# Single-head attention layer followed by a direction-ordered convolutional feed-forward layer

A Trainium2 kernel in raw Bass, and a series of changes to it. Each change is traced through the code, then its result is given.

For each of eight images of 4096 pixels and 192 channels, the kernel projects queries, keys and values in chunks of 512 tokens, runs attention with a true row maximum, and then runs a feed-forward layer whose scan direction is loaded at run time. PE computes one set of scores for the maxima, which the vector engine reduces, and a second set that ACT exponentiates; query tiles for the first set are loaded by the sync queue into slots of `QC`, six in advance of each image and then four in rotation. The pool engine handles normalisation statistics and weighted products. In the feed-forward, ACT and the vector engine share a three-tap convolution over two slots of `HB` and `T`, while PE already computes maxima scores for the next image. Every cross-engine order is a counted semaphore, several of which PE raises at the start so that first waits pass.

## The inputs

The reference program's inputs, by name, type and shape:

~~~text
x: float32 [8, 64, 64, 192]
L0_conv_w_q: float32 [192, 24]
L0_conv_w_k: float32 [192, 24]
L0_conv_w_v: float32 [192, 24]
L0_conv_w_o: float32 [24, 192]
L0_conv_gamma: float32 []
L1_conv_norm_w: float32 [192]
L1_conv_norm_b: float32 [192]
L1_conv_sel_w1: float32 [16, 4]
L1_conv_sel_b1: float32 [16]
L1_conv_sel_w2: float32 [4, 16]
L1_conv_sel_b2: float32 [4]
L1_conv_fc1_w: float32 [384, 192]
L1_conv_fc1_b: float32 [384]
L1_conv_conv_w: float32 [384, 1, 3]
L1_conv_conv_b: float32 [384]
L1_conv_fc2_w: float32 [192, 384]
L1_conv_fc2_b: float32 [192]
~~~

## The kernel

This version passes the check below. Parts that the changes do not touch are left out, as marked.

~~~python
import concourse.bass as bass
from concourse import mybir
from contextlib import ExitStack
F32 = mybir.dt.float32
F32R = mybir.dt.float32r
I32 = mybir.dt.int32
ALU = mybir.AluOpType
ACT = mybir.ActivationFunctionType
AX = mybir.AxisListType
P = 128
B, HH, WW, C = 8, 64, 64, 192
L = HH * WW
HC = C // 2
D = C // 8
DIN = 2 * C
M1 = DIN // P
CH = 512
NCH = L // CH
TC = CH // P
NT = L // P
G = 32
WARM = 4
RW = CH // WW
NQ = NT // WARM
PS_SLOTS = 8
LN_EPS = 1e-5
OW = C + 1
QT = 4
FIRST = TC + 2
AHEAD = FIRST * QT
PAIRS = NT * QT
N_STEPS = 15
N_SETUP = 7 + M1 + 2 + 2 + 1
N_DIR = 17
def conv_seq_two_layers(nc, x, wqkv, wo, gamma, nwb, nwc, nbc, nb0, sw1, sb1, sw2, sb2,
                        fc1, fc1b, cw, cb, fc2, fc2b, consts, out):
    ctx = ExitStack()
    with ctx:
        def sb(name, shape, dt=F32):
            return ctx.enter_context(nc.sbuf_tensor(name, shape, dt))
        def sem(name):
            return ctx.enter_context(nc.semaphore(name))
# ... lines 43 to 46 left out
        WQKV = sb("WQKV", [HC, 2, 3 * G])
        WO = sb("WO", [P, OW])
        gam = sb("gam", [P, 1])
        NWB = sb("NWB", [P, C])
        NWC = sb("NWC", [HC, 2])
        NBC = sb("NBC", [HC, 2])
# ... lines 53 to 55 left out
        CW = sb("CW", [P, M1, 3])
        CB = sb("CB", [P, M1])
# ... lines 58 to 63 left out
        RANK = sb("RANK", [1, 4])
        nbm = sb("nbm", [P, 1])
        XL = sb("XL", [P, 2, TC, C])
        XTC = sb("XTC", [HC, 2, 2, CH])
        QA = sb("QA", [P, L], F32R)
        KA = sb("KA", [P, L], F32R)
        VT = sb("VT", [G, 2, CH])
        V = sb("V", [P, NT, G])
        QC = sb("QC", [P, FIRST * P], F32R)
        MP = sb("MP", [P, FIRST, QT])
        NM = sb("NM", [P, TC])
        PE_ = sb("PE_", [P, PS_SLOTS, CH])
        PVS = sb("PVS", [P, CH])
        XR = sb("XR", [P, TC, C])
        RS = sb("RS", [P, 2])
        X1 = sb("X1", [P, NT, C])
        ST = sb("ST", [P, TC, 6])
        CST = sb("CST", [P, 5, TC])
        TMP = sb("TMP", [P, 6, TC])
        nmr = sb("nmr", [P, TC])
        rstd = sb("rstd", [P, TC])
        XN = sb("XN", [P, TC, C])
        GW = sb("GW", [P, TC, C])
        GS = sb("GS", [P, NT])
        GG = sb("GG", [P, NT])
        DV = sb("DV", [P, NT])
        SA = sb("SA", [P, 2])
        XNT = sb("XNT", [HC, 2, L])
        HB = sb("HB", [P, 2, M1, CH + 2])
        T = sb("T", [P, 2, M1, CH])
        SC = sb("SC", [1, 4])
        HID = sb("HID", [1, 16])
        LG = sb("LG", [1, 4, 16])
        LO = sb("LO", [1, 4])
        MX = sb("MX", [1, 1])
        EQ = sb("EQ", [1, 4])
        DF = sb("DF", [1, 1])
        DI = sb("DI", [1, 1], I32)
        PS = ctx.enter_context(nc.psum_tensor("PS", [P, 8, CH], F32))
# ... lines 103 to 169 left out
        NW = len(loads)
        def score_bank(j, t):
            return (4, 5, 0, 1)[t % 4] if isinstance(j, int) and j == NCH - 1 else 4 + t % 2
        def ahead_bank(quarter, k):
            return (0, 2, 0, 6, 0, 6)[k] if isinstance(quarter, int) and quarter == 0 else 0
        def carry(engine):
            engine.sem_inc(carried, 1)
        @block.sync
        def _(sp):
            for dst, src in loads:
                sp.dma_start(dst, src).then_inc(wload, 16)
            def chunk_of(tensor, b, c):
                return tensor[bass.ds(b, 1), :, bass.ds(c * TC, TC), :].rearrange("a p i c -> (a p) i c")
            def load_x(n, c):
                sp.wait_ge(xt_done, n * NCH + (c + 1))
                carry(sp)
                sp.dma_start(XL[:, c % 2], chunk_of(x_t, n, c)).then_inc(xl_loaded[c % 2], 16)
            def copy_parts(n, i):
                sp.wait_ge(low_done, n * NCH + (2 * i + 4))
                carry(sp)
                cols = slice(i * 2 * CH, (i + 1) * 2 * CH)
                for dst, g, s in ((QA, 1, 0), (QA, 3, 2), (KA, 2, 0), (KA, 3, 1)):
                    sp.dma_start(dst[g * G:(g + 1) * G, cols].bitcast(F32),
                                 dst[s * G:(s + 1) * G, cols].bitcast(F32)).then_inc(parts_copied[i], 16)
            def first_tiles(n):
                sp.wait_ge(parts_copied[0], n * 64 + 64)
                sp.dma_start(QC[:, :].bitcast(F32), QA[:, 0:FIRST * P].bitcast(F32)).then_inc(first_loaded, 16)
            def prepare(n):
                for c in range(2, NCH):
                    load_x(n, c)
                    if c % 2 == 0 and c >= 4:
                        copy_parts(n, c // 2 - 2)
                    if c == 5:
                        first_tiles(n)
                for i in (NCH // 2 - 2, NCH // 2 - 1):
                    copy_parts(n, i)
            def load_query(tile, k, tiles=1):
                sp.dma_start(QC[:, k * P:(k + tiles) * P].bitcast(F32),
                             QA[:, bass.ds(tile * P, tiles * P)].bitcast(F32)).then_inc(qt_loaded[k], 16)
            def first_window(b):
                sp.wait_ge(s1_done, b * PAIRS + AHEAD)
                for t in range(FIRST, FIRST + 4):
                    load_query(t, t % 4)
            def residual(b, j):
                sp.wait_ge(x1_ready, b * (2 * NCH) + j * 2 + 2)
                sp.dma_start(XR[:, :, :], chunk_of(x_t, b, j)).then_inc(xr_loaded, 16)
            def attend(b, j, tiles):
                for k in range(tiles):
                    sp.wait_ge(s1_done, b * PAIRS + j * (4 * QT) + (AHEAD + (k + 1) * QT))
                    load_query(j * 4 + (FIRST + 4 + k), (FIRST + k) % 4)
                    if k == 1:
                        residual(b, j)
                if tiles < 2:
                    residual(b, j)
            def attention(b):
                with sp.Fori(0, NCH - 3) as j:
                    attend(b, j, 4)
                attend(b, NCH - 3, 2)
                attend(b, NCH - 2, 0)
                attend(b, NCH - 1, 0)
            def store(b, c):
                sp.wait_ge(out_ready, b * NCH + c + 2)
                sp.dma_start(chunk_of(out_t, b, c), X1[:, bass.ds(c * TC, TC), :]).then_inc(stored, 16)
            load_x(0, 0)
            load_x(0, 1)
            prepare(0)
            first_window(0)
# ... lines 237 to 251 left out
        def _(pool):
# ... lines 253 to 259 left out
            def statistics(b, c):
                n = b * (NCH * N_STEPS) + c * N_STEPS
                step = [0]
                def op(*parts):
                    for out, x, y, how in parts:
                        step[0] += 1
                        pool.tensor_tensor(out, x, y, how).then_inc(pool_step, 1)
                    pool.wait_ge(pool_step, n + step[0])
                pool.wait_ge(bn_done, b * (2 * NCH) + c * 2 + 2)
                pool.wait_ge(xn_ready, b * NT + c * TC + 1)
                msum, mdiff, vsum, a, y, w = (TMP[:, k, :] for k in range(6))
                op((mdiff, ST[:, :, 1], ST[:, :, 4], ALU.subtract), (vsum, ST[:, :, 2], ST[:, :, 5], ALU.add))
# ... lines 272 to 281 left out
            def weigh(b, c):
                pool.wait_ge(xn_ready, b * NT + c * TC + (TC + 1))
                pool.wait_ge(gs_ready, b * NCH + c + 1)
                pool.tensor_tensor(GW[:, :, :], XN[:, :, :], NWB[:, :].unsqueeze(1).broadcast_to([P, TC, C]),
                                   ALU.mult).then_inc(gw_ready, 1)
                xv = X1[:, bass.ds(c * TC, TC), :]
                pool.tensor_tensor(xv, xv, B2[:, :].unsqueeze(1).broadcast_to([P, TC, C]), ALU.add).then_inc(x1b_ready, 1)
            def attention(b):
                with pool.Fori(0, NCH - 1) as c:
                    statistics(b, c)
                    weigh(b, c)
# ... lines 293 to 300 left out
        def _(act):
# ... lines 302 to 306 left out
            def copy_xt(n, c):
                act.wait_ge(xt_done, n * NCH + (c + 3))
                act.wait_ge(proj_done, n * NCH + (c + 1))
                nc.scalar.activation(XTC[:, c % 2, 0, :], PS[0:HC, 2 * (c % 2), :], ACT.Copy).then_inc(xtc_a, 1)
            def high_parts(n, c):
                act.wait_ge(proj_done, n * NCH + (c + 3))
                cols = slice(c * CH, (c + 1) * CH)
                nc.scalar.activation(VT[:, c % 2, :], PS[2 * G:3 * G, 4 + c % 2, :], ACT.Copy)
                nc.scalar.activation(QA[0:G, cols], PS[0:G, 4 + c % 2, :], ACT.Copy)
                nc.scalar.activation(KA[G:2 * G, cols], PS[G:2 * G, 4 + c % 2, :], ACT.Copy).then_inc(high_done, 1)
            def copy_sums(b, j):
                act.wait_ge(pv_done, b * (NCH * NQ) + j * NQ + (NQ + 2))
                act.wait_ge(o_done, b * (2 * NCH) + j * 2 + 2)
                nc.scalar.activation(PVS[:, :], PS[:, 6, :], ACT.Copy).then_inc(pvs_ready, 1)
            def copy_xnt(b, c, k):
                act.wait_ge(xnt_done, b * (2 * NCH) + c * 2 + (k + 3))
                nc.scalar.activation(XNT[:, k, bass.ds(c * CH, CH)], PS[0:HC, 7, :], ACT.Copy).then_inc(xnt_a, 1)
            def normalise(b, j, t):
                if t == 0:
                    act.wait_ge(rstd_ready, b * NCH + j + 2)
                    act.wait_ge(xnt_done, b * (2 * NCH) + j * 2 + 2)
                    act.wait_ge(gw_ready, b * NCH + j + 1)
                nc.scalar.activation(XN[:, t, :], X1[:, bass.ds(j * TC + t, 1), :].rearrange("p a c -> p (a c)"),
                                     ACT.Identity, bias=nmr[:, t:t + 1], scale=rstd[:, t:t + 1]).then_inc(xn_ready, 1)
            def turn(b, n):
                if b is not None:
                    copy_sums(b, NCH - 1)
                if n is not None:
                    copy_xt(n, 0)
                for c in range(NCH):
                    if n is not None:
                        if c < NCH - 1:
                            copy_xt(n, c + 1)
                        high_parts(n, c)
                    if b is not None:
                        if c == 3:
                            for t in range(TC):
                                normalise(b, NCH - 1, t)
                        if c in (4, 5):
                            copy_xnt(b, NCH - 1, c - 4)
            def maximum_row(b, j):
                act.wait_ge(mrow_done, b * NCH + j + 1)
                nc.scalar.activation(QA[0:1, bass.ds(j * CH, CH)], PS[0:1, 7, :], ACT.Copy).then_inc(qm_ready, 1)
            def attend(b, j, with_max, with_out):
                for t in range(NT):
                    if t % WARM == 0:
                        act.wait_ge(pv_done, b * (NCH * NQ) + j * NQ + (t // WARM + 1))
                    act.wait_ge(s2_done, b * (NCH * NT) + j * NT + (t + 1))
                    nc.scalar.activation(PE_[:, t % PS_SLOTS, :], PS[:, score_bank(j, t), :], ACT.Exp).then_inc(exp_done, 1)
                    if with_out:
                        if t == 3:
                            copy_sums(b, j - 1)
                        if t in (17, 19, 21, 23):
                            normalise(b, j - 1, (t - 17) // 2)
                        if t in (26, 30):
                            copy_xnt(b, j - 1, 0 if t == 26 else 1)
                    if with_max and t == 22:
                        maximum_row(b, j + 1)
            def attention(b):
                maximum_row(b, 0)
                attend(b, 0, True, False)
                with act.Fori(1, NCH - 1) as j:
                    attend(b, j, True, True)
                attend(b, NCH - 1, False, True)
            def hidden_chunk(b, c, s):
                act.wait_ge(conv_done, b * NCH + c + 1)
                for m in range(M1):
                    act.wait_ge(fc1_done, b * (NCH * M1) + c * M1 + (m + 1))
                    nc.scalar.activation(HB[:, s, m, 1:CH + 1], PS[:, 3 + m, :], ACT.Identity,
                                         bias=FB1[:, m:m + 1]).then_inc(h_ready, 1)
            def middle_tap(b, c, s):
                act.wait_ge(fc2_done, b * (2 * NCH) + c * 2 + 2)
                act.wait_ge(h_ready, b * (NCH * M1) + c * M1 + 2 * M1)
                for m in range(M1):
                    ins = nc.scalar.activation(T[:, s, m, :], HB[:, s, m, 1:CH + 1], ACT.Identity,
                                               bias=CB[:, m:m + 1], scale=CW[:, m, 1:2])
                ins.then_inc(mid_ready, 1)
            def gelu(b, c, s):
                act.wait_ge(conv_done, b * NCH + c + 3)
                nc.scalar.activation(T[:, s], T[:, s], ACT.Gelu).then_inc(gelu_done, 1)
            def feed_forward(b):
                hidden_chunk(b, 0, 0)
                middle_tap(b, 0, 0)
                hidden_chunk(b, 1, 1)
                with act.Fori(0, NCH // 2 - 1) as i:
                    for u in range(2):
                        gelu(b, i * 2 + u, u)
                        middle_tap(b, i * 2 + (u + 1), 1 - u)
                        hidden_chunk(b, i * 2 + (u + 2), u)
                gelu(b, NCH - 2, 0)
                middle_tap(b, NCH - 1, 1)
                gelu(b, NCH - 1, 1)
            turn(None, 0)
            with act.Fori(0, B - 1) as b:
                attention(b)
                turn(b, b + 1)
                feed_forward(b)
            attention(B - 1)
            turn(B - 1, None)
            feed_forward(B - 1)
        @block.vector
        def _(dve):
# ... lines 409 to 418 left out
            def copy_xt(n, c):
                dve.wait_ge(xt_done, n * NCH + (c + 3))
                dve.wait_ge(proj_done, n * NCH + (c + 1))
                nc.vector.tensor_copy(XTC[:, c % 2, 1, :], PS[0:HC, 2 * (c % 2) + 1, :]).then_inc(xtc_v, 1)
            def low_parts(n, c):
                cols = slice(c * CH, (c + 1) * CH)
                dve.wait_ge(high_done, n * NCH + (c + 1))
                nc.vector.tensor_tensor(QA[2 * G:3 * G, cols], PS[0:G, 4 + c % 2, :], QA[0:G, cols].bitcast(F32),
                                        ALU.subtract)
                nc.vector.scalar_tensor_tensor(KA[0:G, cols], PS[G:2 * G, 4 + c % 2, :], ident[G:2 * G, G:G + 1],
                                               KA[G:2 * G, cols].bitcast(F32), ALU.add, ALU.subtract).then_inc(low_done, 1)
            def copy_v(n, c):
                dve.wait_ge(vt_done, n * NCH + (c + 1))
                nc.vector.tensor_copy(V[:, c * TC:(c + 1) * TC, 0:D],
                                      PS[:, 6, 0:TC * G].rearrange("p (t e) -> p t e", e=G)[:, :, 0:D]).then_inc(v_ready, 1)
            def take_max(b, unit, tile, quarter, bank):
                dve.wait_ge(s1_done, b * PAIRS + unit + 1)
                if isinstance(quarter, int):
                    where = MP[:, tile, quarter:quarter + 1]
                else:
                    where = MP[:, tile, bass.ds(quarter, 1)]
                nc.vector.tensor_reduce(where, PS[:, bank:bank + 2, :], AX.XY, ALU.max).then_inc(max_done, 1)
            def join_max(b, j, units):
                dve.wait_ge(max_done, b * PAIRS + units + 2)
                nc.vector.tensor_reduce(NM[:, :], MP[:, 0:TC, :], AX.X, ALU.max, negate=True).then_inc(nm_ready, 1)
            def add_layer0(b, j, h):
                n = b * (2 * NCH) + j * 2
                if h == 0:
                    dve.wait_ge(xr_loaded, b * (16 * NCH) + j * 16 + 16)
                    dve.wait_ge(stored, b * (16 * NCH) + 16)
                dve.wait_ge(o_done, n + (h + 3))
                ov = PS[:, 7, 0:2 * OW].rearrange("p (t c) -> p t c", c=OW)
                nc.vector.reciprocal(RS[:, :], ov[:, :, C]).then_inc(rs_ready, 1)
                dve.wait_ge(rs_ready, n + (h + 1))
                for t in range(2):
                    ins = nc.vector.scalar_tensor_tensor(
                        X1[:, bass.ds(j * TC + (2 * h + t), 1), :].rearrange("p a c -> p (a c)"),
                        ov[:, t, 0:C], RS[:, t:t + 1], XR[:, 2 * h + t, :], ALU.mult, ALU.add)
                ins.then_inc(x1_ready, 1)
            def token_statistics(b, j, h):
                if h == 0:
                    dve.wait_ge(rstd_ready, b * NCH + j + 1)
                dve.wait_ge(x1_ready, b * (2 * NCH) + j * 2 + (h + 3))
                carry(dve)
                for t in range(2):
                    ins = nc.vector.bn_stats(ST[:, 2 * h + t, :],
                                             X1[:, bass.ds(j * TC + (2 * h + t), 1), :].rearrange("p a c -> p (a c)"))
                ins.then_inc(bn_done, 1)
            def sum_weighted(b, j):
                dve.wait_ge(gw_ready, b * NCH + j + 2)
                nc.vector.tensor_reduce(GS[:, bass.ds(j * TC, TC)], GW[:, :, :], AX.X, ALU.add).then_inc(gs_ready, 1)
            def attend(b, j, units, with_out):
                for u in range(max(units, 1)):
                    if u < units:
                        take_max(b, j * (4 * QT) + (AHEAD + u), (u // QT + FIRST) % 4, u % QT, 2 * (u % 2))
                    if with_out:
                        if u == 2 or units == 0:
                            add_layer0(b, j - 1, 0)
                        if u == 3 or units == 0:
                            token_statistics(b, j - 1, 0)
                        if u == 4 or units == 0:
                            add_layer0(b, j - 1, 1)
                        if u == 5 or units == 0:
                            token_statistics(b, j - 1, 1)
                    if u == 2 * QT - 1:
                        join_max(b, j + 1, j * (4 * QT) + (AHEAD + 2 * QT))
                        dve.wait_ge(nm_ready, b * NCH + j + 2)
                    if with_out and (u == min(14, units - 1) or units == 0):
                        sum_weighted(b, j - 1)
            def attention(b):
                attend(b, 0, 4 * QT, False)
                with dve.Fori(1, NCH - 2) as j:
                    attend(b, j, 4 * QT, True)
                attend(b, NCH - 2, 2 * QT, True)
                attend(b, NCH - 1, 0, True)
            step = [0]
            def link(b, ins):
                step[0] += 1
                ins.then_inc(dir_step, 1)
                dve.wait_ge(dir_step, b * N_DIR + step[0])
            def gradient_input(b):
                dve.wait_ge(gs_ready, b * NCH + (NCH + 1))
                nc.vector.tensor_scalar(GG[:, :], GS[:, :], 1.0 / C, nbm[:, 0:1], ALU.mult, ALU.add).then_inc(g_ready, 1)
            def gradient_sums(b):
                step[0] = 0
                dve.wait_ge(diff_done, b + 1)
                link(b, nc.vector.tensor_copy(DV[:, :], PS[:, 7, NT:2 * NT]))
                link(b, nc.vector.tensor_tensor(DV[:, 0:NT - 1], PS[:, 7, NT + 1:2 * NT], DV[:, 0:NT - 1], ALU.subtract))
                link(b, nc.vector.tensor_reduce(SA[:, 0:1], PS[:, 7, 0:NT], AX.X, ALU.add, apply_absolute_value=True))
                link(b, nc.vector.tensor_reduce(SA[:, 1:2], DV[:, 0:NT - 1], AX.X, ALU.add, apply_absolute_value=True))
                dve.sem_inc(sa_ready, 1)
# ... lines 510 to 529 left out
            def turn(b, n):
                if n is not None:
                    copy_xt(n, 0)
                for c in range(NCH):
                    if n is not None:
                        if c < NCH - 1:
                            copy_xt(n, c + 1)
                        low_parts(n, c)
                        if c >= 1:
                            copy_v(n, c - 1)
                    if b is not None:
                        if c in (0, 1):
                            add_layer0(b, NCH - 1, c)
                            token_statistics(b, NCH - 1, c)
                        if c == 5:
                            sum_weighted(b, NCH - 1)
                            gradient_input(b)
                        if c == 6:
                            gradient_sums(b)
                        if c == 7:
                            choose_direction(b)
                if n is not None:
                    copy_v(n, NCH - 1)
            def halos(b, c, s):
                dve.wait_ge(h_ready, b * (NCH * M1) + c * M1 + 2 * M1)
                nc.vector.tensor_copy(HB[:, 1 - s, :, CH + 1:CH + 2], HB[:, s, :, 1:2])
                nc.vector.tensor_copy(HB[:, s, :, 0:1], HB[:, 1 - s, :, CH:CH + 1]).then_inc(halo, 1)
                dve.wait_ge(halo, b * (NCH + 1) + c + 1)
            def first_tap(b, c, s):
                dve.wait_ge(mid_ready, b * NCH + c + 1)
                for m in range(M1):
                    ins = nc.vector.scalar_tensor_tensor(T[:, s, m, :], HB[:, s, m, 0:CH], CW[:, m, 0:1], T[:, s, m, :],
                                                         ALU.mult, ALU.add)
                ins.then_inc(tap, 1)
            def last_tap(b, c, s):
                dve.wait_ge(tap, b * NCH + c + 1)
                for m in range(M1):
                    ins = nc.vector.scalar_tensor_tensor(T[:, s, m, :], HB[:, s, m, 2:CH + 2], CW[:, m, 2:3], T[:, s, m, :],
                                                         ALU.mult, ALU.add)
                ins.then_inc(conv_done, 1)
            def add_layer1(b, c):
                dve.wait_ge(x1b_ready, b * NCH + c + 1)
                for h in range(2):
                    dve.wait_ge(fc2_done, b * (2 * NCH) + c * 2 + (h + 5))
                    xv = X1[:, bass.ds(c * TC + 2 * h, 2), :]
                    ins = nc.vector.tensor_tensor(xv, PS[:, 6 + h, 0:2 * C].rearrange("p (t c) -> p t c", c=C), xv, ALU.add)
                ins.then_inc(out_ready, 1)
            def ahead(n, quarter, tiles):
                if n is not None:
                    for k in tiles:
                        take_max(n, quarter * FIRST + k, k, quarter, ahead_bank(quarter, k))
            def end_ahead(n):
                if n is not None:
                    join_max(n, 0, AHEAD)
                    dve.wait_ge(nm_ready, n * NCH + 1)
                    nc.vector.tensor_copy(MP[:, 0:FIRST - TC, :], MP[:, TC:FIRST, :]).then_inc(early_moved, 1)
                    dve.wait_ge(early_moved, n + 1)
            def feed_forward(b, n):
                nc.vector.memset(HB[:, 0, :, 0:1], 0.0).then_inc(halo, 1)
                ahead(n, 0, range(FIRST))
                halos(b, 1, 1)
                first_tap(b, 0, 0)
                last_tap(b, 0, 0)
                with dve.Fori(0, NCH // 2 - 1) as i:
                    for u in range(2):
                        ahead(n, i + 1, (3 * u,))
                        halos(b, i * 2 + (u + 2), u)
                        first_tap(b, i * 2 + (u + 1), 1 - u)
                        ahead(n, i + 1, (3 * u + 1,))
                        last_tap(b, i * 2 + (u + 1), 1 - u)
                        ahead(n, i + 1, (3 * u + 2,))
                        add_layer1(b, i * 2 + u)
                end_ahead(n)
                nc.vector.memset(HB[:, 1, :, CH + 1:CH + 2], 0.0).then_inc(halo, 1)
                dve.wait_ge(halo, b * (NCH + 1) + NCH + 1)
                first_tap(b, NCH - 1, 1)
                last_tap(b, NCH - 1, 1)
                add_layer1(b, NCH - 2)
                add_layer1(b, NCH - 1)
            turn(None, 0)
            for q in range(QT):
                ahead(0, q, range(FIRST))
            end_ahead(0)
            with dve.Fori(0, B - 1) as b:
                attention(b)
                turn(b, b + 1)
                feed_forward(b, b + 1)
            attention(B - 1)
# ... lines 618 to 620 left out
        def _(pe):
# ... lines 622 to 628 left out
            for s, count in ((xt_done, 2), (xtc_a, 2), (xtc_v, 2), (proj_done, 2), (low_done, 2), (v_ready, 1),
                             (max_done, 2), (exp_done, 2), (pv_done, 2), (pvs_ready, 1), (o_done, 2), (x1_ready, 2),
                             (rstd_ready, 1), (xn_ready, 1), (gw_ready, 1), (gs_ready, 1), (xnt_done, 2), (h_ready, M1),
                             (conv_done, 2), (fc2_done, 4), (out_ready, 1), (stored, 16)):
                pe.sem_inc(s, count)
            def transpose_x(n, c):
                u = c % 2
                pe.wait_ge(xl_loaded[u], n * (8 * NCH) + (c // 2 + 1) * 16)
                pe.wait_ge(xtc_a, n * NCH + (c + 1))
                pe.wait_ge(xtc_v, n * NCH + (c + 1))
                for t in range(TC):
                    for k in range(2):
                        ins = nc.tensor.transpose(PS[0:HC, 2 * u + k, t * P:(t + 1) * P],
                                                  XL[:, u, t, k * HC:(k + 1) * HC], ident[:, :])
                ins.then_inc(xt_done, 1)
            def project(n, c):
                u = c % 2
                pe.wait_ge(low_done, n * NCH + (c + 1))
                pe.wait_ge(xtc_a, n * NCH + (c + 3))
                pe.wait_ge(xtc_v, n * NCH + (c + 3))
                for k in range(2):
                    ins = nc.tensor.matmul(PS[0:3 * G, 4 + u, :], WQKV[:, k, :], XTC[:, u, k, :],
                                           start=(k == 0), stop=(k == 1))
                ins.then_inc(proj_done, 1)
            def v_by_key(n, c):
                pe.wait_ge(high_done, n * NCH + (c + 1))
                pe.wait_ge(v_ready, n * NCH + (c + 1))
                for t in range(TC):
                    ins = nc.tensor.matmul(PS[:, 6, t * G:(t + 1) * G], VT[:, c % 2, t * P:(t + 1) * P],
                                           ident[0:G, 0:G], start=True, stop=True)
                ins.then_inc(vt_done, 1)
            def scores_for_max(b, unit, slot, quarter, bank, free):
                pe.wait_ge(max_done, b * PAIRS + unit + free)
                for h in range(2):
                    if isinstance(quarter, int):
                        keys = KA[:, (2 * quarter + h) * CH:(2 * quarter + h + 1) * CH]
                    else:
                        keys = KA[:, bass.ds(quarter * (2 * CH) + h * CH, CH)]
                    ins = nc.tensor.matmul(PS[:, bank + h, :], QC[:, slot * P:(slot + 1) * P], keys, start=True, stop=True)
                ins.then_inc(s1_done, 1)
            def scores_ahead(n, quarter, tiles):
                for k in tiles:
                    scores_for_max(n, quarter * FIRST + k, k, quarter, ahead_bank(quarter, k),
                                   1 if isinstance(quarter, int) and quarter == 0 else 2)
            def maximum_row(b, j):
                pe.wait_ge(nm_ready, b * NCH + j + 1)
                for t in range(TC):
                    ins = nc.tensor.transpose(PS[0:1, 7, t * P:(t + 1) * P], NM[:, t:t + 1], ident[:, :])
                ins.then_inc(mrow_done, 1)
            def output_projection(b, j, h):
                if h == 0:
                    pe.wait_ge(pvs_ready, b * NCH + j + 2)
                    pe.wait_ge(xnt_a, b * (2 * NCH) + j * 2)
                pe.wait_ge(x1_ready, b * (2 * NCH) + j * 2 + (h + 2))
                for t in range(2):
                    ins = nc.tensor.matmul(PS[:, 7, t * OW:(t + 1) * OW], PVS[:, (2 * h + t) * P:(2 * h + t + 1) * P],
                                           WO[:, :], start=True, stop=True)
                ins.then_inc(o_done, 1)
            def transpose_xn(b, j, k):
                if k == 0:
                    pe.wait_ge(x1_ready, b * (2 * NCH) + j * 2 + 4)
                    if isinstance(j, int):
                        pe.wait_ge(qm_ready, b * NCH + NCH)
                    else:
                        pe.wait_ge(qm_ready, b * NCH + j + 3)
                    pe.wait_ge(xn_ready, b * NT + j * TC + (TC + 1))
                else:
                    pe.wait_ge(xnt_a, b * (2 * NCH) + j * 2 + 1)
                for t in range(TC):
                    ins = nc.tensor.transpose(PS[0:HC, 7, t * P:(t + 1) * P], XN[:, t, k * HC:(k + 1) * HC], ident[:, :])
                ins.then_inc(xnt_done, 1)
            def sums_quad(b, j, q):
                pe.wait_ge(exp_done, b * (NCH * NT) + j * NT + (WARM * q + WARM + 2))
                if q == 0:
                    pe.wait_ge(pvs_ready, b * NCH + j + 1)
                for g in range(WARM):
                    t = WARM * q + g
                    ins = nc.tensor.matmul(PS[g * G:(g + 1) * G, 6, :], V[:, t, :], PE_[:, t % PS_SLOTS, :],
                                           start=(q == 0), stop=(q == NQ - 1))
                ins.then_inc(pv_done, 1)
            def attend(b, j, units, with_out):
                pe.wait_ge(qm_ready, b * NCH + j + 1)
                def maxima(u):
                    if u < units:
                        slot = (u // QT + FIRST) % 4
                        if u % QT == 0:
                            pe.wait_ge(qt_loaded[slot], b * (16 * len(range(FIRST + u // QT, NT, 4))) + j * 16 + 16)
                        scores_for_max(b, j * (4 * QT) + (AHEAD + u), slot, u % QT, 2 * (u % 2), 1)
                for q in range(NQ):
                    for g in range(WARM):
                        t = WARM * q + g
                        if units or t < 2:
                            pe.wait_ge(exp_done, b * (NCH * NT) + j * NT + (t + 1))
                        elif t < 4:
                            pe.wait_ge(max_done, b * PAIRS + (PAIRS + 2))
                        else:
                            pe.wait_ge(exp_done, b * (NCH * NT) + j * NT + (t - 1))
                        nc.tensor.matmul(PS[:, score_bank(j, t), :], KA[:, t * P:(t + 1) * P], QA[:, bass.ds(j * CH, CH)],
                                         start=True, stop=True).then_inc(s2_done, 1)
                        if g == 1:
                            maxima(2 * q)
                            if with_out and q in (1, 2):
                                output_projection(b, j - 1, q - 1)
                            if q == 5 and units:
                                if with_out:
                                    pe.wait_ge(x1_ready, b * (2 * NCH) + j * 2 + 2)
                                maximum_row(b, j + 1)
                            if with_out and q in (6, 7):
                                transpose_xn(b, j - 1, q - 6)
                            maxima(2 * q + 1)
                    if q >= 1:
                        sums_quad(b, j, q - 1)
                    elif with_out:
                        sums_quad(b, j - 1, NQ - 1)
            def attention(b):
                pe.wait_ge(v_ready, b * NCH + (NCH + 1))
                maximum_row(b, 0)
                attend(b, 0, 4 * QT, False)
                with pe.Fori(1, NCH - 2) as j:
                    attend(b, j, 4 * QT, True)
                attend(b, NCH - 2, 2 * QT, True)
                attend(b, NCH - 1, 0, True)
                sums_quad(b, NCH - 1, NQ - 1)
            def turn(b, n):
                if n is not None:
                    transpose_x(n, 0)
                for c in range(NCH):
                    if n is not None:
                        if c < NCH - 1:
                            transpose_x(n, c + 1)
                        project(n, c)
                        if c >= 1:
                            v_by_key(n, c - 1)
                    if b is not None:
                        if c in (0, 1):
                            output_projection(b, NCH - 1, c)
                        if c in (4, 5):
                            transpose_xn(b, NCH - 1, c - 4)
                        if c == 6:
                            pe.wait_ge(g_ready, b + 1)
                            pe.wait_ge(xnt_a, b * (2 * NCH) + 2 * NCH)
                            nc.tensor.matmul(PS[:, 7, 0:NT], wdiff[:, :], GG[:, :], start=True, stop=True)
                            nc.tensor.matmul(PS[:, 7, NT:2 * NT], swap[:, :], GG[:, :],
                                             start=True, stop=True).then_inc(diff_done, 1)
                        if c == 7:
                            pe.wait_ge(sa_ready, b + 1)
                            nc.tensor.matmul(PS[:, 7, 0:2], mean_w[:, :], SA[:, :], start=True, stop=True).then_inc(mean_done, 1)
                if n is not None:
                    v_by_key(n, NCH - 1)
            def feed_forward(b, n):
# ... lines 779 to 786 left out
                pe.wait_ge(dir_ready, b * 2 + 2)
                carry(pe)
                direction = pe.value_load(DI[0:1, 0:1], min_val=0, max_val=15)
                def ahead(quarter, tiles):
                    if n is not None:
                        scores_ahead(n, quarter, tiles)
                def hidden(c):
                    def products(view, place, apart=False):
                        for m in range(M1):
                            pe.wait_ge(h_ready, b * (NCH * M1) + c * M1 + (m + 1))
                            if apart:
                                carry(pe)
                            for k in range(2):
                                ins = nc.tensor.matmul(place(m), W1[:, k, m * P:(m + 1) * P], view(k),
                                                       start=(k == 0), stop=(k == 1))
                            ins.then_inc(fc1_done, 1)
                    def bank(m):
                        return PS[:, 3 + m, :]
                    def columns(first):
                        return lambda k: XNT[:, k, :].rearrange("p (h w) -> p w h", w=WW)[:, bass.ds(first, RW), :]
                    with pe.If(direction >= 8):
                        products(lambda k: XNT[:, k, bass.ds(c * CH, CH)], bank)
                    with pe.Else():
                        with pe.If(direction >= 2):
                            products(columns(c * RW), bank)
                        with pe.Else():
                            products(columns((NCH - 1 - c) * RW),
                                     lambda m: bank(m).rearrange("p (w h) -> p w h", h=HH)[:, ::-1, :], True)
                        pe.nop()
                    pe.nop()
                def project_out(c, s, between=()):
                    pe.wait_ge(gelu_done, b * NCH + c + 1)
                    pe.wait_ge(out_ready, b * NCH + c + 1)
                    for h in range(2):
                        for t in range(2):
                            for m in range(M1):
                                ins = nc.tensor.matmul(PS[:, 6 + h, t * C:(t + 1) * C],
                                                       T[:, s, m, (2 * h + t) * P:(2 * h + t + 1) * P], W2[:, m, :],
                                                       start=(m == 0), stop=(m == M1 - 1))
                        ins.then_inc(fc2_done, 1)
                        if h < len(between):
                            ahead(*between[h])
                if n is not None:
                    pe.wait_ge(max_done, n * PAIRS + (2 + 2))
                hidden(0)
                ahead(0, (2, 3))
                hidden(1)
                ahead(0, (4, 5))
                if n is not None:
                    for copied in parts_copied[1:]:
                        pe.wait_ge(copied, n * 64 + 64)
                        carry(pe)
                with pe.Fori(0, NCH // 2 - 1) as i:
                    hidden(i * 2 + 2)
                    ahead(i + 1, (0,))
                    project_out(i * 2, 0, ((i + 1, (1,)), (i + 1, (2,))))
                    hidden(i * 2 + 3)
                    ahead(i + 1, (3,))
                    project_out(i * 2 + 1, 1, ((i + 1, (4,)), (i + 1, (5,))))
                project_out(NCH - 2, 0)
                project_out(NCH - 1, 1)
# ... lines 848 to 853 left out
            pe.wait_ge(first_loaded, 16)
            for q in range(QT):
                pe.wait_ge(parts_copied[q], 64)
                scores_ahead(0, q, range(FIRST))
            with pe.Fori(0, B - 1) as b:
                attention(b)
# ... lines 860 to 864 left out
def kernel(**inputs):
# ... lines 866 to 869 left out
    def halves(w):
        return np.ascontiguousarray(w.reshape(2, HC, -1).transpose(1, 0, 2))
    def tiles(w):
        return np.ascontiguousarray(w.reshape(M1, P, -1).transpose(1, 0, 2))
    def rows(w):
        return np.ascontiguousarray(np.broadcast_to(w.reshape(1, -1), (P, w.size)))
# ... lines 876 to 901 left out
    for name, v in arrays.items():
        v = np.ascontiguousarray(v)
        given[f"in_{name}"] = v
        args[name] = nc.dram_tensor(f"in_{name}", v.shape, mybir.dt.from_np(v.dtype), kind="ExternalInput").ap()
    out = nc.dram_tensor("out_x", (B, L, C), F32, kind="ExternalOutput").ap()
# ... lines 907 to 910 left out
~~~

## The check

Each version is built for the chip and then run in the instruction-level simulator with its race detector on. The run must end, and the outputs must be finite and agree with the reference within bounds. A version can fail by a data race (a PSUM bank conflict among them), a semaphore race, a deadlock, NaN or inf, wrong values, a read of memory that it has not written, or a refusal by the build. The simulator fills memory that was never written with NaN and refuses most reads of bytes that still belong to an earlier tile.

## Change 1, to the kernel above

~~~diff
--- before.py
+++ after.py
@@ -208,7 +208,7 @@
                              QA[:, bass.ds(tile * P, tiles * P)].bitcast(F32)).then_inc(qt_loaded[k], 16)
             def first_window(b):
                 sp.wait_ge(s1_done, b * PAIRS + AHEAD)
-                for t in range(FIRST, FIRST + 4):
+                for t in range(5, 9):
                     load_query(t, t % 4)
             def residual(b, j):
                 sp.wait_ge(x1_ready, b * (2 * NCH) + j * 2 + 2)
@@ -216,7 +216,7 @@
             def attend(b, j, tiles):
                 for k in range(tiles):
                     sp.wait_ge(s1_done, b * PAIRS + j * (4 * QT) + (AHEAD + (k + 1) * QT))
-                    load_query(j * 4 + (FIRST + 4 + k), (FIRST + k) % 4)
+                    load_query(j * 4 + (9 + k), (k + 1) % 4)
                     if k == 1:
                         residual(b, j)
                 if tiles < 2:
@@ -224,7 +224,7 @@
             def attention(b):
                 with sp.Fori(0, NCH - 3) as j:
                     attend(b, j, 4)
-                attend(b, NCH - 3, 2)
+                attend(b, NCH - 3, 3)
                 attend(b, NCH - 2, 0)
                 attend(b, NCH - 1, 0)
             def store(b, c):
~~~

On the sync queue, `first_window` now loads query tiles 5 to 8, `attend` loads tile `j * 4 + 9 + k` into slot `(k + 1) % 4`, and chunk `NCH - 3` loads three tiles. Two things are to be checked: whether each `qt_loaded[slot]` count that PE's `maxima` waits for stands for the tile it then reads, and whether each load into `QC` follows the last read of that slot.

`first_window` now puts tiles 5, 6, 7, 8 into slots 1, 2, 3, 0, and `attend` at j = 0 puts tiles 9 to 12 into the same four. PE's `slot = (u // QT + FIRST) % 4`, with `FIRST` = 6, takes slots 2, 3, 0, 1 for tiles 6, 7, 8, 9. Slots 2, 3 and 0 agree at the first count of 16. For slot 1 that 16 is tile 5, while tile 9 brings `qt_loaded[1]` to 32. At u = 12 in batch 0 PE waits only for `j * 16 + 16` = 16.

Tile 9's load is issued once `s1_done` reaches 28, after u = 3, and no wait ties u = 12 to its completion. PE therefore reads slot 1 of `QC` while that DMA may be writing it: a race.

Loads do follow earlier reads: tile 13 waits for `s1_done` 44, past the count of 40 after u = 15. A second fault lies a batch later: slot 1 gets seven loads per batch where PE counts six, so batch 1's wait for 112 is met by batch 0.

Verdict: it fails with a data race.

Result: the version failed with a data race.

~~~text
RaceCondition: Single-core race (core 0)
READ(QC) without proper synchronization with prior op WRITE(QC) that updates qt_loaded1 to 32, but this READ only waited on qt_loaded1 >= 16. The prior op is SDMA packets on HWDGE queue of SP (qSPDynamicHW) engines 0,1,2,3,4,5,6,7,8,9,10,11,12,13,14,15 (#50 on engine 0).
Prior Instruction I-157 :  SP DMACopy out=[dt.float32@QC_set+128:[[768, 128], [1, 128]]] in=[dt.float32@QA_set:R[SP_tmp_155][[4096, 128], [1, 128]]] queue=qSPDynamicHW mode=Copy oob_is_err=True cce_op=AluOpType.bypass single_packet=False ant_dge_precooked=False  update:S[qt_loaded1]+=16
[cut]
~~~

## Change 2, to the kernel above

~~~diff
--- before.py
+++ after.py
@@ -320,7 +320,8 @@
                 nc.scalar.activation(PVS[:, :], PS[:, 6, :], ACT.Copy).then_inc(pvs_ready, 1)
             def copy_xnt(b, c, k):
                 act.wait_ge(xnt_done, b * (2 * NCH) + c * 2 + (k + 3))
-                nc.scalar.activation(XNT[:, k, bass.ds(c * CH, CH)], PS[0:HC, 7, :], ACT.Copy).then_inc(xnt_a, 1)
+                nc.scalar.activation(XNT[:, k, :].rearrange("p (w h) -> p w h", h=HH)[:, :, bass.ds(c * RW, RW)],
+                                     PS[0:HC, 7, :].rearrange("p (h w) -> p w h", w=WW), ACT.Copy).then_inc(xnt_a, 1)
             def normalise(b, j, t):
                 if t == 0:
                     act.wait_ge(rstd_ready, b * NCH + j + 2)
@@ -356,11 +357,11 @@
                     if with_out:
                         if t == 3:
                             copy_sums(b, j - 1)
-                        if t in (17, 19, 21, 23):
-                            normalise(b, j - 1, (t - 17) // 2)
-                        if t in (26, 30):
-                            copy_xnt(b, j - 1, 0 if t == 26 else 1)
-                    if with_max and t == 22:
+                        if t in (19, 21, 23, 25):
+                            normalise(b, j - 1, (t - 19) // 2)
+                        if t in (27, 31):
+                            copy_xnt(b, j - 1, 0 if t == 27 else 1)
+                    if with_max and t == 17:
                         maximum_row(b, j + 1)
             def attention(b):
                 maximum_row(b, 0)
@@ -390,11 +391,11 @@
                 hidden_chunk(b, 1, 1)
                 with act.Fori(0, NCH // 2 - 1) as i:
                     for u in range(2):
+                        middle_tap(b, i * 2 + (u + 1), 1 - u)
                         gelu(b, i * 2 + u, u)
-                        middle_tap(b, i * 2 + (u + 1), 1 - u)
                         hidden_chunk(b, i * 2 + (u + 2), u)
+                middle_tap(b, NCH - 1, 1)
                 gelu(b, NCH - 2, 0)
-                middle_tap(b, NCH - 1, 1)
                 gelu(b, NCH - 1, 1)
             turn(None, 0)
             with act.Fori(0, B - 1) as b:
@@ -586,25 +587,26 @@
                     dve.wait_ge(early_moved, n + 1)
             def feed_forward(b, n):
                 nc.vector.memset(HB[:, 0, :, 0:1], 0.0).then_inc(halo, 1)
-                ahead(n, 0, range(FIRST))
+                ahead(n, 0, (0, 1, 2, 3))
+                dve.wait_ge(halo, b * (NCH + 1) + 1)
+                first_tap(b, 0, 0)
                 halos(b, 1, 1)
-                first_tap(b, 0, 0)
                 last_tap(b, 0, 0)
+                ahead(n, 0, (4, 5))
+                first_tap(b, 1, 1)
                 with dve.Fori(0, NCH // 2 - 1) as i:
                     for u in range(2):
-                        ahead(n, i + 1, (3 * u,))
+                        ahead(n, i + 1, (3 * u, 3 * u + 1))
                         halos(b, i * 2 + (u + 2), u)
-                        first_tap(b, i * 2 + (u + 1), 1 - u)
-                        ahead(n, i + 1, (3 * u + 1,))
                         last_tap(b, i * 2 + (u + 1), 1 - u)
                         ahead(n, i + 1, (3 * u + 2,))
                         add_layer1(b, i * 2 + u)
-                end_ahead(n)
+                        first_tap(b, i * 2 + (u + 2), u)
                 nc.vector.memset(HB[:, 1, :, CH + 1:CH + 2], 0.0).then_inc(halo, 1)
                 dve.wait_ge(halo, b * (NCH + 1) + NCH + 1)
-                first_tap(b, NCH - 1, 1)
                 last_tap(b, NCH - 1, 1)
                 add_layer1(b, NCH - 2)
+                end_ahead(n)
                 add_layer1(b, NCH - 1)
             turn(None, 0)
             for q in range(QT):
@@ -687,10 +689,6 @@
             def transpose_xn(b, j, k):
                 if k == 0:
                     pe.wait_ge(x1_ready, b * (2 * NCH) + j * 2 + 4)
-                    if isinstance(j, int):
-                        pe.wait_ge(qm_ready, b * NCH + NCH)
-                    else:
-                        pe.wait_ge(qm_ready, b * NCH + j + 3)
                     pe.wait_ge(xn_ready, b * NT + j * TC + (TC + 1))
                 else:
                     pe.wait_ge(xnt_a, b * (2 * NCH) + j * 2 + 1)
@@ -710,10 +708,11 @@
                 pe.wait_ge(qm_ready, b * NCH + j + 1)
                 def maxima(u):
                     if u < units:
-                        slot = (u // QT + FIRST) % 4
                         if u % QT == 0:
-                            pe.wait_ge(qt_loaded[slot], b * (16 * len(range(FIRST + u // QT, NT, 4))) + j * 16 + 16)
-                        scores_for_max(b, j * (4 * QT) + (AHEAD + u), slot, u % QT, 2 * (u % 2), 1)
+                            slot = (u // QT + 1) % 4
+                            per = 7 if slot else 6
+                            pe.wait_ge(qt_loaded[slot], b * (16 * per) + j * 16 + 16)
+                        scores_for_max(b, j * (4 * QT) + (AHEAD + u), (u // QT + 1) % 4, u % QT, 2 * (u % 2), 1)
                 for q in range(NQ):
                     for g in range(WARM):
                         t = WARM * q + g
@@ -729,12 +728,12 @@
                             maxima(2 * q)
                             if with_out and q in (1, 2):
                                 output_projection(b, j - 1, q - 1)
-                            if q == 5 and units:
+                            if with_out and q in (5, 6):
+                                transpose_xn(b, j - 1, q - 5)
+                            if q == NQ - 1 and units:
                                 if with_out:
-                                    pe.wait_ge(x1_ready, b * (2 * NCH) + j * 2 + 2)
+                                    pe.wait_ge(xnt_a, b * (2 * NCH) + j * 2)
                                 maximum_row(b, j + 1)
-                            if with_out and q in (6, 7):
-                                transpose_xn(b, j - 1, q - 6)
                             maxima(2 * q + 1)
                     if q >= 1:
                         sums_quad(b, j, q - 1)
@@ -803,9 +802,9 @@
                     def bank(m):
                         return PS[:, 3 + m, :]
                     def columns(first):
-                        return lambda k: XNT[:, k, :].rearrange("p (h w) -> p w h", w=WW)[:, bass.ds(first, RW), :]
+                        return lambda k: XNT[:, k, bass.ds(first * HH, CH)]
                     with pe.If(direction >= 8):
-                        products(lambda k: XNT[:, k, bass.ds(c * CH, CH)], bank)
+                        products(lambda k: XNT[:, k, :].rearrange("p (w h) -> p h w", h=HH)[:, bass.ds(c * RW, RW), :], bank)
                     with pe.Else():
                         with pe.If(direction >= 2):
                             products(columns(c * RW), bank)
~~~

`XNT` becomes column-major, `maxima` takes its slot from `(u // QT + 1) % 4`, and the maximum row, normalisation, transposes and convolution taps are reordered across three engines. Two things are to be checked: whether the `mrow_done` and `xn_ready` counts awaited in `attend` can be reached without scores or exponentials behind those waits, and whether the `QC` slot `maxima` reads holds the tile `load_query` put there for that unit.

At j = 0 ACT calls `maximum_row(b, j + 1)` after exponential 17 and waits for `mrow_done`. PE makes that row under `if q == NQ - 1 and units:`, behind score 29. Score t of batch 0 needs `exp_done` >= t + 1; the starting 2 plus exponentials 0 to 17 give 20, and score 20 needs 21. ACT waits for the row and PE for exponential 18, a closed circle. From j = 1 `xn_ready` closes another: the transpose behind score 21 needs a normalisation that ACT runs after exponential 25.

`first_window` loads tiles 6, 7, 8, 9 into slots 2, 3, 0, 1, but `maxima` now takes slots 1, 2, 3, 0. Units 0 to 3 read tile 9 for tile 6, wrong though ordered. At u = 4 PE waits for `qt_loaded[2]` >= 16, the first load. After u = 3 `s1_done` is 28, which releases SP's load of tile 10 into slot 2, raising that semaphore to 32.

Nothing orders the read of slot 2 against that write, so `QC` races. Unit 4 comes behind score 9, ahead of the stall at score 20, so the race is met first.

Verdict: it fails with a data race.

Result: the version failed with a data race.

~~~text
RaceCondition: Single-core race (core 0)
READ(QC) without proper synchronization with prior op WRITE(QC) that updates qt_loaded2 to 32, but this READ only waited on qt_loaded2 >= 16. The prior op is SDMA packets on HWDGE queue of SP (qSPDynamicHW) engines 0,1,2,3,4,5,6,7,8,9,10,11,12,13,14,15 (#50 on engine 0).
Prior Instruction I-157 :  SP DMACopy out=[dt.float32@QC_set+256:[[768, 128], [1, 128]]] in=[dt.float32@QA_set:R[SP_tmp_155][[4096, 128], [1, 128]]] queue=qSPDynamicHW mode=Copy oob_is_err=True cce_op=AluOpType.bypass single_packet=False ant_dge_precooked=False  update:S[qt_loaded2]+=16
[cut]
~~~

## Change 3, to the kernel above

~~~diff
--- before.py
+++ after.py
@@ -320,7 +320,8 @@
                 nc.scalar.activation(PVS[:, :], PS[:, 6, :], ACT.Copy).then_inc(pvs_ready, 1)
             def copy_xnt(b, c, k):
                 act.wait_ge(xnt_done, b * (2 * NCH) + c * 2 + (k + 3))
-                nc.scalar.activation(XNT[:, k, bass.ds(c * CH, CH)], PS[0:HC, 7, :], ACT.Copy).then_inc(xnt_a, 1)
+                nc.scalar.activation(XNT[:, k, :].rearrange("p (w h) -> p w h", h=HH)[:, :, bass.ds(c * RW, RW)],
+                                     PS[0:HC, 7, :].rearrange("p (h w) -> p w h", w=WW), ACT.Copy).then_inc(xnt_a, 1)
             def normalise(b, j, t):
                 if t == 0:
                     act.wait_ge(rstd_ready, b * NCH + j + 2)
@@ -356,11 +357,11 @@
                     if with_out:
                         if t == 3:
                             copy_sums(b, j - 1)
-                        if t in (17, 19, 21, 23):
-                            normalise(b, j - 1, (t - 17) // 2)
-                        if t in (26, 30):
-                            copy_xnt(b, j - 1, 0 if t == 26 else 1)
-                    if with_max and t == 22:
+                        if t in (19, 21, 23, 25):
+                            normalise(b, j - 1, (t - 19) // 2)
+                        if t in (27, 31):
+                            copy_xnt(b, j - 1, 0 if t == 27 else 1)
+                    if with_max and t == 17:
                         maximum_row(b, j + 1)
             def attention(b):
                 maximum_row(b, 0)
@@ -729,13 +730,15 @@
                             maxima(2 * q)
                             if with_out and q in (1, 2):
                                 output_projection(b, j - 1, q - 1)
-                            if q == 5 and units:
+                            if q == 4 and units:
                                 if with_out:
                                     pe.wait_ge(x1_ready, b * (2 * NCH) + j * 2 + 2)
                                 maximum_row(b, j + 1)
-                            if with_out and q in (6, 7):
-                                transpose_xn(b, j - 1, q - 6)
+                            if with_out and q == 7:
+                                transpose_xn(b, j - 1, 1)
                             maxima(2 * q + 1)
+                    if with_out and q == 6:
+                        transpose_xn(b, j - 1, 0)
                     if q >= 1:
                         sums_quad(b, j, q - 1)
                     elif with_out:
@@ -803,9 +806,9 @@
                     def bank(m):
                         return PS[:, 3 + m, :]
                     def columns(first):
-                        return lambda k: XNT[:, k, :].rearrange("p (h w) -> p w h", w=WW)[:, bass.ds(first, RW), :]
+                        return lambda k: XNT[:, k, bass.ds(first * HH, CH)]
                     with pe.If(direction >= 8):
-                        products(lambda k: XNT[:, k, bass.ds(c * CH, CH)], bank)
+                        products(lambda k: XNT[:, k, :].rearrange("p (w h) -> p h w", h=HH)[:, bass.ds(c * RW, RW), :], bank)
                     with pe.Else():
                         with pe.If(direction >= 2):
                             products(columns(c * RW), bank)
~~~

`copy_xnt` now stores `XNT` column-major with the views in `hidden` exchanged to match, and in `attend` the maximum row moves earlier while normalisation, the first transpose and the `XNT` copies move later. Two things are to be checked: whether every user of `PS` bank 7 in `attend` still waits for the one before it without a cycle, and whether all three direction branches read `XNT` in the order their outputs expect.

Bank 7 passes from the output projections (q = 1, 2) to the maximum row (q = 4) and the transposes (end of q = 6, then q = 7). The row, behind score 17, waits for `x1_ready` >= `j * 2 + 2`; less the starting 2, both halves of chunk j - 1 have been read. Its `nm_ready` needs maxima through u = 7, issued at q = 3. ACT copies the row after exponential 17, whose score is out. The first transpose waits for that copy through `qm_ready` and for four normalisations, the last behind exponential 25; score 27 is already issued. The second waits for the copy behind exponential 27, and the next `output_projection` for the one behind 31. No wait has its own signal behind it.

`copy_xnt` stores pixel (h, w) at w * 64 + h. The `direction >= 8` view takes eight rows with w innermost, raster order. `columns` reads 512 elements from `first * HH`: eight columns, h innermost. The third branch starts at (7 - c) * 512, and its output still reverses w. In `turn` PE waits for all 16 `xnt_a` copies before the direction matmuls.

Verdict: it passes the check.

Result: the version passed the check.

## Change 4, on top of change 3

~~~diff
--- before.py
+++ after.py
@@ -391,11 +391,11 @@
                 hidden_chunk(b, 1, 1)
                 with act.Fori(0, NCH // 2 - 1) as i:
                     for u in range(2):
+                        middle_tap(b, i * 2 + (u + 1), 1 - u)
                         gelu(b, i * 2 + u, u)
-                        middle_tap(b, i * 2 + (u + 1), 1 - u)
                         hidden_chunk(b, i * 2 + (u + 2), u)
+                middle_tap(b, NCH - 1, 1)
                 gelu(b, NCH - 2, 0)
-                middle_tap(b, NCH - 1, 1)
                 gelu(b, NCH - 1, 1)
             turn(None, 0)
             with act.Fori(0, B - 1) as b:
@@ -587,25 +587,26 @@
                     dve.wait_ge(early_moved, n + 1)
             def feed_forward(b, n):
                 nc.vector.memset(HB[:, 0, :, 0:1], 0.0).then_inc(halo, 1)
-                ahead(n, 0, range(FIRST))
+                ahead(n, 0, (0, 1, 2, 3))
+                dve.wait_ge(halo, b * (NCH + 1) + 1)
+                first_tap(b, 0, 0)
                 halos(b, 1, 1)
-                first_tap(b, 0, 0)
                 last_tap(b, 0, 0)
+                ahead(n, 0, (4, 5))
+                first_tap(b, 1, 1)
                 with dve.Fori(0, NCH // 2 - 1) as i:
                     for u in range(2):
-                        ahead(n, i + 1, (3 * u,))
+                        ahead(n, i + 1, (3 * u, 3 * u + 1))
                         halos(b, i * 2 + (u + 2), u)
-                        first_tap(b, i * 2 + (u + 1), 1 - u)
-                        ahead(n, i + 1, (3 * u + 1,))
                         last_tap(b, i * 2 + (u + 1), 1 - u)
                         ahead(n, i + 1, (3 * u + 2,))
                         add_layer1(b, i * 2 + u)
-                end_ahead(n)
+                        first_tap(b, i * 2 + (u + 2), u)
                 nc.vector.memset(HB[:, 1, :, CH + 1:CH + 2], 0.0).then_inc(halo, 1)
                 dve.wait_ge(halo, b * (NCH + 1) + NCH + 1)
-                first_tap(b, NCH - 1, 1)
                 last_tap(b, NCH - 1, 1)
                 add_layer1(b, NCH - 2)
+                end_ahead(n)
                 add_layer1(b, NCH - 1)
             turn(None, 0)
             for q in range(QT):
~~~

In the feed-forward, ACT runs `middle_tap` of the next chunk before `gelu`, and the vector engine runs `first_tap` one step earlier, regroups its `ahead` maxima and delays `end_ahead`. Two things are to be checked: whether the waits on `mid_ready`, `fc2_done`, `s1_done` and `conv_done` can all be met in the new order, and whether each tap reads `HB` edge columns holding its own chunk's halo.

Call the loop step e = `i * 2 + u`, counts in batch 0. `middle_tap` of chunk e + 1 waits for `fc2_done` >= 2e + 4; less the starting 4, that is `project_out` through chunk e - 1, whose `gelu` ACT has already run. `gelu` of chunk e waits for `conv_done` >= e + 3, which is `last_tap` of chunk e, issued before step e. So `project_out` of e can run, and the scores PE places behind its halves need only the maxima that the vector engine takes first in its step. In quarter 0, score 3 precedes `hidden(1)`, so four maxima fit ahead of `halos(b, 1, 1)`. The other two now follow `last_tap(b, 0, 0)`, but unit 6's `max_done` wait, ahead of `project_out` of chunk 0 in PE's stream, still covers the read of unit 5's banks 6 and 7. `first_tap` of e + 2 needs a `middle_tap` waiting on `project_out` of e, which `add_layer1` has just read. No wait is circular.

`first_tap(b, 0, 0)` reads column 0 of slot 0 behind the wait for the memset's `halo` count, b * 9 + 1. Later chunks run it behind their own `halos`, which waits for its count. It stops at column 511, so the right halo can come later. `last_tap` of c follows `halos` of c + 1, or the closing memset's count of 9. ACT refills a slot only after `conv_done`.

Verdict: it passes the check.

Result: the version passed the check.
